# Diagonal weight matrices moved from ScalarE to VectorE, and the one-row-per-token table fetches redistributed between the SP and Activation queues

A Trainium2 kernel in raw Bass, reviewed for correctness before it was run.

## The reference

~~~python
import numpy as np
import jax
import jax.numpy as jnp
def _softmax(x, axis=-1):
    return jax.nn.softmax(x, axis=axis)
def _gelu(x):
    return jax.nn.gelu(x, approximate=True)
def _silu(x):
    return jax.nn.silu(x)
def _sigmoid(x):
    return jax.nn.sigmoid(x)
def _layernorm(x, axis=-1, eps=1e-05):
    m = jnp.mean(x, axis=axis, keepdims=True)
    v = jnp.var(x, axis=axis, keepdims=True)
    return (x - m) / jnp.sqrt(v + eps)
def _scatter_add(tgt, idx, src, axis=0):
    return tgt.at[idx].add(src)
def _segment_sum(src, seg, n):
    return jax.ops.segment_sum(src, seg, n)
kernel_name = 'mk_adj_ffn_d1_adj_r2_6849b8'
def setup_inputs(seed: int=0):
    np.random.seed(seed)
    _w = jnp.asarray
    def _rec_inputs():
        import jax
        import jax.numpy as jnp
        _gk = jax.random.key(seed)
        x = -0.0002928 + 1 * jax.random.normal(jax.random.fold_in(_gk, 1), (8, 1024, 128), jnp.float32)
        _a = jax.random.bernoulli(jax.random.fold_in(_gk, 2), 0.0078125, (1024, 1024))
        _a = jnp.logical_or(_a, jnp.swapaxes(_a, -1, -2))
        _a = jnp.logical_or(_a, jnp.eye(1024, dtype=bool))
        adj = _a.astype(jnp.int32)
        return (x, adj)
    x, adj = _rec_inputs()
    def _L0_gnn_setup():
        import jax, jax.numpy as jnp
        import numpy as np
        ALPHA = 0.2
        key = jax.random.key(seed)
        k1, k2, k3, k4 = jax.random.split(key, 4)
        B, N, Din, Dout = (8, 1024, 128, 128)
        h = jax.random.normal(k1, (B, N, Din), dtype=jnp.float32)
        adj = jax.random.randint(k2, (N, N), 0, 2, dtype=jnp.int32)
        w_bound = float(np.sqrt(6.0 / (Din + Dout)))
        a_bound = float(np.sqrt(6.0 / (2 * Dout + 1)))
        W = jax.random.uniform(k3, (Din, Dout), dtype=jnp.float32, minval=-w_bound, maxval=w_bound)
        a = jax.random.uniform(k4, (2 * Dout, 1), dtype=jnp.float32, minval=-a_bound, maxval=a_bound)
        return {'h': h, 'adj': adj, 'W': W, 'a': a}
    _L0_gnn_all = _L0_gnn_setup()
    _L0_gnn_in = {k: v for k, v in _L0_gnn_all.items() if k in ('W', 'a')}
    del _L0_gnn_all
    def _L0_ffn_setup():
        import jax, jax.numpy as jnp
        import numpy as np
        DIM = 128
        HEADS = 8
        NUM_KEYS = 128
        NUM_KV = NUM_KEYS ** 2
        PK_TOPK = 16
        FINAL_TOPK = 16
        DIM_KEY = DIM // 2
        P = 2
        def _pk(x, Wq_pk, pk_keys):
            b, n, _ = x.shape
            q = (x @ Wq_pk).reshape(b, n, P, HEADS, DIM_KEY).transpose(2, 0, 1, 3, 4)
            sim = jnp.einsum('pbnhd,pkhd->pbnhk', q, pk_keys)
            scores, idx = jax.lax.top_k(sim, PK_TOPK)
            idx0 = idx[0]
            idx1 = idx[1] * NUM_KEYS
            index = (idx0[..., :, None] + idx1[..., None, :]).reshape(b, n, HEADS, PK_TOPK * PK_TOPK)
            score = (scores[0][..., :, None] + scores[1][..., None, :]).reshape(b, n, HEADS, PK_TOPK * PK_TOPK)
            final_scores, pk_idx = jax.lax.top_k(score, FINAL_TOPK)
            final_indices = jnp.take_along_axis(index, pk_idx, axis=-1)
            final_scores = jax.nn.softmax(final_scores, axis=-1)
            return (final_scores, final_indices)
        key = jax.random.key(seed)
        ks = jax.random.split(key, 7)
        b, n = (2, 512)
        std = 0.02
        x = jax.random.normal(ks[0], (b, n, DIM), dtype=jnp.float32)
        Wq_pk = jax.random.normal(ks[1], (DIM, P * HEADS * DIM_KEY), dtype=jnp.float32) * std
        pk_keys = jax.random.normal(ks[2], (P, NUM_KEYS, HEADS, DIM_KEY), dtype=jnp.float32) * std
        Wq = jax.random.normal(ks[3], (DIM, HEADS * DIM), dtype=jnp.float32) * std
        keys_table = jax.random.normal(ks[4], (NUM_KV * HEADS, DIM), dtype=jnp.float32) * std
        values_table = jax.random.normal(ks[5], (NUM_KV * HEADS, DIM), dtype=jnp.float32) * std
        Wo = jax.random.normal(ks[6], (DIM * HEADS, DIM), dtype=jnp.float32) * std
        return {'x': x, 'Wq_pk': Wq_pk, 'pk_keys': pk_keys, 'Wq': Wq, 'keys_table': keys_table, 'values_table': values_table, 'Wo': Wo}
    _L0_ffn_all = _L0_ffn_setup()
    _L0_ffn_in = {k: v for k, v in _L0_ffn_all.items() if k in ('Wq_pk', 'pk_keys', 'Wq', 'keys_table', 'values_table', 'Wo')}
    del _L0_ffn_all
    return {'x': x, 'adj': adj, 'L0_gnn_W': _L0_gnn_in['W'], 'L0_gnn_a': _L0_gnn_in['a'], 'L0_ffn_Wq_pk': _L0_ffn_in['Wq_pk'], 'L0_ffn_pk_keys': _L0_ffn_in['pk_keys'], 'L0_ffn_Wq': _L0_ffn_in['Wq'], 'L0_ffn_keys_table': _L0_ffn_in['keys_table'], 'L0_ffn_values_table': _L0_ffn_in['values_table'], 'L0_ffn_Wo': _L0_ffn_in['Wo']}
def reference(x, adj, L0_gnn_W, L0_gnn_a, L0_ffn_Wq_pk, L0_ffn_pk_keys, L0_ffn_Wq, L0_ffn_keys_table, L0_ffn_values_table, L0_ffn_Wo):
    import jax
    import jax.numpy as jnp
    def _L0_gnn_ref(h, adj, W, a):
        import jax, jax.numpy as jnp
        import numpy as np
        ALPHA = 0.2
        Wh = jnp.matmul(h, W)
        D = W.shape[1]
        e_src = jnp.matmul(Wh, a[:D])
        e_dst = jnp.matmul(Wh, a[D:])
        e = e_src + jnp.swapaxes(e_dst, 1, 2)
        e = jnp.where(e > 0, e, ALPHA * e)
        mask = (adj > 0)[None, :, :]
        e = jnp.where(mask, e, -jnp.inf)
        alpha_w = jax.nn.softmax(e, axis=-1)
        h_prime = jnp.matmul(alpha_w, Wh)
        return jax.nn.elu(h_prime)
    def _L0_ffn_ref(x, Wq_pk, pk_keys, Wq, keys_table, values_table, Wo):
        import jax, jax.numpy as jnp
        import numpy as np
        DIM = 128
        HEADS = 8
        NUM_KEYS = 128
        NUM_KV = NUM_KEYS ** 2
        PK_TOPK = 16
        FINAL_TOPK = 16
        DIM_KEY = DIM // 2
        P = 2
        def _pk(x, Wq_pk, pk_keys):
            b, n, _ = x.shape
            q = (x @ Wq_pk).reshape(b, n, P, HEADS, DIM_KEY).transpose(2, 0, 1, 3, 4)
            sim = jnp.einsum('pbnhd,pkhd->pbnhk', q, pk_keys)
            scores, idx = jax.lax.top_k(sim, PK_TOPK)
            idx0 = idx[0]
            idx1 = idx[1] * NUM_KEYS
            index = (idx0[..., :, None] + idx1[..., None, :]).reshape(b, n, HEADS, PK_TOPK * PK_TOPK)
            score = (scores[0][..., :, None] + scores[1][..., None, :]).reshape(b, n, HEADS, PK_TOPK * PK_TOPK)
            final_scores, pk_idx = jax.lax.top_k(score, FINAL_TOPK)
            final_indices = jnp.take_along_axis(index, pk_idx, axis=-1)
            final_scores = jax.nn.softmax(final_scores, axis=-1)
            return (final_scores, final_indices)
        b, n, d = x.shape
        q = (x @ Wq).reshape(b, n, HEADS, DIM) * DIM ** (-0.5)
        kv_scores, indices = _pk(x, Wq_pk, pk_keys)
        offsets = jnp.arange(HEADS, dtype=indices.dtype) * NUM_KV
        ind = indices + offsets[None, None, :, None]
        k = jnp.einsum('bnhk,bnhkd->bnhd', kv_scores, keys_table[ind])
        v = jnp.einsum('bnhk,bnhkd->bnhd', kv_scores, values_table[ind])
        sim = jnp.einsum('bihd,bjhd->bhij', q, k)
        neg = -jnp.finfo(sim.dtype).max
        causal = jnp.tril(jnp.ones((n, n), dtype=bool))
        sim = jnp.where(causal, sim, neg)
        attn = jax.nn.softmax(sim, axis=-1)
        out = jnp.einsum('bhij,bjhd->bhid', attn, v)
        out = out.transpose(0, 2, 1, 3).reshape(b, n, HEADS * DIM)
        return out @ Wo
    x = x + _L0_gnn_ref(_layernorm(x, axis=-1), adj, L0_gnn_W, L0_gnn_a)
    x = x + _L0_ffn_ref(_layernorm(x, axis=-1), L0_ffn_Wq_pk, L0_ffn_pk_keys, L0_ffn_Wq, L0_ffn_keys_table, L0_ffn_values_table, L0_ffn_Wo)
    return x
_drawn_inputs = setup_inputs
def setup_inputs(seed=0):
    import zlib
    import numpy as np
    out = dict(_drawn_inputs(seed))
    spreads = {}
    factors = {'L0_ffn_Wq_pk': 8.0,
     'L0_ffn_pk_keys': 8.0,
     'L0_ffn_Wq': 64.0,
     'L0_ffn_keys_table': 64.0,
     'L0_ffn_values_table': 8.0,
     'L0_ffn_Wo': 8.0}
    for name, (base, spread) in spreads.items():
        noise = np.random.default_rng([zlib.crc32(name.encode()), seed]).standard_normal(out[name].shape)
        drawn = base * np.exp(spread * noise) if base else spread * noise
        out[name] = jnp.asarray(drawn.astype(out[name].dtype))
    for name, factor in factors.items():
        out[name] = (out[name] * factor).astype(out[name].dtype)
    return out
~~~

## The kernel before

This version passed the check below.

Parts that the change does not touch are left out, as marked.

~~~python
from contextlib import ExitStack
import concourse.bass as bass
from concourse import mybir
ALU = mybir.AluOpType
ACT = mybir.ActivationFunctionType
F32 = mybir.dt.float32
BF16 = mybir.dt.bfloat16
I32 = mybir.dt.int32
U32 = mybir.dt.uint32
U8 = mybir.dt.uint8
AX_X = mybir.AxisListType.X
P = 128
BATCH = 8
N = 1024
TILES = N // P
HEADS = 8
DK = 64
TOPK = 16
NUM_KV = P * P
KV = 2 * P
KV_BYTES = 4 * KV
RING = 4
UNITS = TILES
PE_ROWS = 8
EPS = 1e-5
ALPHA = 0.2
EDGE = 256
LEAD = 2
SUMMED = UNITS - LEAD
FAR = (3, 7)
NEAR = (0, 4)
SETS = FAR + NEAR
NEAR_UNITS = 4
FAR_ROW = TOPK - 1
LOADED = 32
HIDDEN = 8
BIG = 1e30
TAKEN = -3e38
STAIRS = [(0, 1, 16), (1, 1, 8), (2, 2, 5), (4, 4, 3), (8, 8, 1)]
CAND = sum(i * j for _, i, j in STAIRS)
def gat_and_product_key_attention(nc, x, adj, W, WT, a, WqpkT, keysT, Wq, table, Wo, out):
    with ExitStack() as ctx:
        def sb(name, shape, dt=F32):
            return ctx.enter_context(nc.sbuf_tensor(name, shape, dt))
        def bank(name, shape):
            return ctx.enter_context(nc.psum_tensor(name, shape, F32))
        def sem(name):
            return ctx.enter_context(nc.semaphore(name))
        ident = sb("ident", [P, P])
        causal = sb("causal", [P, P])
        rank_u = sb("rank_u", [P, CAND], U32)
# ... lines 52 to 194 left out
        HALVES = [1 + (t >= 4) for t in range(TILES)]
        HALVES_ALL = sum(HALVES)
# ... lines 197 to 204 left out
        def _(sp):
# ... lines 206 to 214 left out
            def stores(b):
                for t in range(TILES):
                    sp.wait_ge(y_added, b * HEADS * UNITS + (HEADS - 1) * UNITS + t + 1)
                    sp.sem_inc(sp_mark, 1)
                    src = acc[:, bass.ds(b % 2, 1), t * P:(t + 1) * P].rearrange("p o n -> p (o n)")
                    dst_ = out[bass.ds(b, 1), t * P:(t + 1) * P, :].rearrange("o p n -> (o p) n")
                    sp.dma_start(dst_, src).then_inc(out_dma, 16)
            def load(b):
                sp.wait_ge(g_xn, b * TILES)
                sp.sem_inc(sp_mark, 1)
                sp.dma_start(xin[:], x[bass.ds(b, 1)].rearrange("o (t p) d -> (o p) t d", p=P)) \
                    .then_inc(x_dma, 16)
            def far_begin(n, i):
                sp.wait_ge(idx_ready, n * UNITS + SETS[i] + 1)
                sp.sem_inc(sp_mark, 1)
                with nc.allow_non_contiguous_dma(reason="one table address of each token"):
                    sp.dma_start(far_row[0:1, i, :], far_at[:, i:i + 1]).then_inc(far_row_dma[i], 16)
            def far_fetch(n, i, stop=P):
                sp.wait_ge(far_row_dma[i], n * 16)
                sp.sem_inc(sp_mark, 1)
                if not (isinstance(n, int) and n == 1):
                    sp.wait_ge(rows_summed, (n - 1) * UNITS + SETS[i] + 1)
                    sp.sem_inc(sp_mark, 1)
                for q in range(0, stop, LOADED):
                    _, at = nc.values_load_multi_w_load_instructions(
                        far_row[0:1, i, q:q + LOADED], engines=[mybir.EngineType.SP],
                        min_val=0, max_val=(HEADS * NUM_KV - 1) * KV_BYTES,
                        skip_runtime_bounds_check_because="made of two positions below 128 and a head below 8")
                    for j in range(LOADED):
                        sp.dma_start(far[q + j:q + j + 1, i, :].bitcast(U8), table_bytes[bass.ds(at[j], KV_BYTES)]) \
                            .then_inc(far_dma[i], 16)
            last_set = len(FAR) - 1
            def far_sets(n, sets, final=False):
                for i in sets:
                    if i < last_set:
                        far_begin(n, i + 1)
                    elif not final:
                        far_begin(n + 1, 0)
                    far_fetch(n, i)
            def turn(b):
                far_sets((b + 1) * HEADS, range(0, last_set))
                stores(b)
                far_sets((b + 1) * HEADS, range(last_set, last_set + 1))
            load(1)
            far_begin(1, last_set + 1)
            far_fetch(1, last_set + 1)
            far_begin(1, 0)
            far_begin(1, last_set + 2)
            far_fetch(1, 0)
            far_begin(1, 1)
            far_fetch(1, last_set + 2, P - LOADED)
            far_begin(2, 0)
            far_fetch(1, 1)
            with sp.Fori(2, HEADS) as h:
                far_sets(h, range(len(FAR)))
            with sp.Fori(0, BATCH - 2) as b:
                load(b + 2)
                turn(b)
                with sp.Fori(1, HEADS) as h:
                    far_sets((b + 1) * HEADS + h, range(len(FAR)))
            turn(BATCH - 2)
            with sp.Fori(1, HEADS - 1) as h:
                far_sets((BATCH - 1) * HEADS + h, range(len(FAR)))
            far_sets(BATCH * HEADS - 1, range(len(FAR)), True)
            stores(BATCH - 1)
            sp.wait_ge(out_dma, BATCH * TILES * 16)
        @block.gpsimd
        def _(pool):
            nc.gpsimd.memset(ident[:], 0.0).then_inc(consts, 1)
            nc.gpsimd.memset(causal[:], 0.0).then_inc(consts, 1)
            nc.gpsimd.iota(rank_u[:], pattern=[[1, CAND]], base=0, channel_multiplier=0).then_inc(consts, 1)
            for h in range(HEADS):
                nc.gpsimd.memset(head_row[:, h:h + 1], float(h * NUM_KV)).then_inc(consts, 1)
            pool.wait_ge(consts, 3 + HEADS)
            nc.gpsimd.affine_select(out=ident[:], in_=ident[:], compare_op=ALU.not_equal, fill=1.0,
                                    base=0, pattern=[[-1, P]], channel_multiplier=1).then_inc(consts, 1)
            nc.gpsimd.affine_select(out=causal[:], in_=causal[:], compare_op=ALU.is_ge, fill=-BIG,
                                    base=0, pattern=[[-1, P]], channel_multiplier=1).then_inc(consts, 1)
            def gathers(t, first=False):
                for k in range(TOPK if first or t not in SETS else FAR_ROW):
                    pool.indirect_dma_start(
                        out=ring[:, t % RING, k, :], out_offset=None, in_=table,
                        in_offset=bass.IndirectOffsetOnAxis(ap=idx[:, t, k:k + 1], axis=0)) \
                        .then_inc(pe_rows_dma[t] if k < PE_ROWS else dve_rows_dma[t], 16)
            for t in range(UNITS):
                pool.wait_ge(idx_ready, t + 1)
                if t == 0:
                    pool.wait_ge(pk_mm, 4)
                if t >= RING:
                    pool.wait_ge(rows_summed, t - RING + 1)
                gathers(t, True)
            with pool.Fori(1, BATCH * HEADS) as n:
                for t in range(UNITS):
                    pool.wait_ge(idx_ready, n * UNITS + t + 1)
                    pool.wait_ge(rows_summed, n * UNITS + t - RING + 1)
                    pool.sem_inc(pool_mark, 1)
                    gathers(t)
        @block.scalar
        def _(act):
# ... lines 314 to 339 left out
            def graph_keep(bn, it, g):
                act.wait_ge(g_xnT, g + 1)
                act.sem_inc(act_mark, 1)
                nc.scalar.copy(xnT[:, bass.ds(bn % 2, 1), bass.ds(it * P, P)].rearrange("p o n -> p (o n)"),
                               ps_t[:, 1, :]).then_inc(g_xnT_copied, 1)
            def choose_begin(b, a_unit, t):
                if not isinstance(a_unit, int) or a_unit >= 2:
                    act.wait_ge(q_mm, a_unit - 1)
                act.wait_ge(g_xnT_copied, b * TILES + t + 1)
                act.sem_inc(act_mark, 1)
                nc.scalar.copy(xt[:, t % 2, :],
                               xnT[:, bass.ds(b % 2, 1), t * P:(t + 1) * P].rearrange("p o n -> p (o n)")) \
                    .then_inc(xt_copied, 1)
            def choose_query(a_unit, t):
                act.wait_ge(q_mm, a_unit + 1)
                nc.scalar.mul(qT[:, t * P:(t + 1) * P], ps_t[:, 2, :], float(P) ** -0.5).then_inc(q_copied, 1)
            def choose_softmax(a_unit):
                act.wait_ge(top_ready, a_unit + 1)
                nc.scalar.activation(ew[:], top[:], ACT.Exp, bias=ntop[:, 0:1],
                                     accum_out=ewsum[:, 0:1]).then_inc(exp_top, 1)
            def query_weights(h, heads_done):
                act.wait_ge(q_mm, heads_done * UNITS)
                act.sem_inc(act_mark, 1)
                nc.scalar.copy(wq_cur[:], wq[:, bass.ds(h, 1), :].rearrange("p o n -> p (o n)")) \
                    .then_inc(wq_copied, 1)
            def diagonals(n, t):
                act.wait_ge(pw_mm, n * UNITS + t)
                act.wait_ge(wgt_ready, n * UNITS + t + 1)
                for k in range(PE_ROWS):
                    nc.scalar.mul(diag[:, k, :], ident[:], wgt[:, t, k:k + 1]).then_inc(diag_ready, 1)
            def attend_begin(n, t):
                act.wait_ge(k_tp, n * UNITS + t + 1)
                nc.scalar.copy(kT[:, t * P:(t + 1) * P], ps_t[:, 0, :]).then_inc(k_copied, 1)
            def attend_exp(n, t):
                cols = (t + 1) * P
                act.wait_ge(max_ready, n * UNITS + t + 1)
                nc.scalar.activation(prob[:, 0:cols], ps_s[:, 0:cols], ACT.Exp, bias=nmax[:, 0:1],
                                     accum_out=psum_row[:, 0:1]).then_inc(p_exp, 1)
            def attend_turned(n, t):
                cols = (t + 1) * P
                for c in range(HALVES[t]):
                    m = min(512, cols - 512 * c)
                    act.wait_ge(p_tp, halves(n, t) + c + 1)
                    nc.scalar.copy(probT[:, c * 512:c * 512 + m], ps_p[:, c, 0:m]).then_inc(p_copied, 1)
            def attend_out(n, t):
                act.wait_ge(o_mm, n * UNITS + t + 1)
                nc.scalar.copy(oT[:], oT_ps).then_inc(o_copied, 1)
            def near_begin(n, i):
                act.wait_ge(idx_ready, n * UNITS + SETS[i] + 1)
                act.sem_inc(act_mark, 1)
                with nc.allow_non_contiguous_dma(reason="one table address of each token"):
                    act.dma_start(far_row[0:1, i, :], far_at[:, i:i + 1]).then_inc(far_row_dma[i], 16)
            def near_load(n, i, part):
                if part in (0, NEAR_UNITS - 1):
                    act.wait_ge(far_row_dma[i], n * 16)
                    act.sem_inc(act_mark, 1)
                    act.wait_ge(rows_summed, (n - 1) * UNITS + SETS[i] + 1)
                    act.sem_inc(act_mark, 1)
                q = part * LOADED
                _, at = nc.values_load_multi_w_load_instructions(
                    far_row[0:1, i, q:q + LOADED], engines=[mybir.EngineType.Activation],
                    min_val=0, max_val=(HEADS * NUM_KV - 1) * KV_BYTES,
                    skip_runtime_bounds_check_because="made of two positions below 128 and a head below 8")
                return at
            def near_rows(i, part, at, rows):
                for j in rows:
                    q = part * LOADED + j
                    act.dma_start(far[q:q + 1, i, :].bitcast(U8), table_bytes[bass.ds(at[j], KV_BYTES)]) \
                        .then_inc(far_dma[i], 16)
            act.wait_ge(aux_mm, 1)
            nc.scalar.copy(w_ext[:, P:P + 1], wh_ps[:, 0:1]).then_inc(aux_copied, 1)
            nc.scalar.copy(w_dst[:], wh_ps[:, 1:P + 1]).then_inc(aux_copied, 1)
            projection(0)
            for g in range(4):
                act.wait_ge(pk_mm, g + 1)
                nc.scalar.copy(pk[:].rearrange("p h s n -> p (h s n)")[:, g * 512:(g + 1) * 512],
                               ps_s[:, g % 2 * 512:(g % 2 + 1) * 512]).then_inc(pk_copied, 1)
            act.wait_ge(in_dma, 4 * 16)
            nc.scalar.copy(wq_cur[:], wq[:, 0, :]).then_inc(wq_copied, 1)
            graph_exp(0)
            graph_copy(0)
            for it in range(TILES):
                if it >= LEAD:
                    diagonals(0, it - LEAD)
                graph_elu(it)
                graph_sqrt(it)
                graph_keep(0, it, it)
                choose_begin(0, it, it)
                choose_query(it, it)
                if it < TILES - 1:
                    graph_exp(it + 1)
                    graph_copy(it + 1)
                choose_softmax(it)
            choose_begin(0, UNITS, 0)
            diagonals(0, SUMMED)
            query_weights(1, 1)
            def head(b, h, n, graph, ahead, first=False):
                if ahead and not first:
                    query_weights((h + 1) % HEADS, n + 1)
                for t in range(UNITS):
                    g = n + TILES
                    behind = (n, t - 1) if t else (n - 1, UNITS - 1)
                    if graph and t == 4:
                        graph_elu(g)
                    if graph and t == 5:
                        graph_sqrt(g)
                    if t or not first:
                        attend_exp(*behind)
                    if graph and t == 6:
                        graph_keep(b + 1, h, g)
                    if ahead and t in (1, 1 + NEAR_UNITS) and not first:
                        near_begin(n + 1, len(FAR) + t // NEAR_UNITS)
                    if ahead:
                        t1 = (t + 1) % UNITS
                        n1 = n + 1 + (t + 1) // UNITS
                        choose_begin(n1 // HEADS if graph else BATCH - 1, n1 * UNITS + t1, t1)
                    if t or not first:
                        attend_turned(*behind)
                    if ahead:
                        choose_softmax((n + 1) * UNITS + t)
                    attend_begin(n, t)
                    if t < UNITS - 1:
                        if not first or t + 1 > SUMMED:
                            diagonals(n, t + 1)
                    elif ahead:
                        diagonals(n + 1, 0)
                    fetch = not first and (ahead or t == 0)
                    if fetch:
                        near = len(FAR) + (t - 1) % UNITS // NEAR_UNITS
                        part = (t - 1) % NEAR_UNITS
                        at = near_load(n + 1 if t else n, near, part)
                        near_rows(near, part, at, range(0, HIDDEN))
                    if t or not first:
                        attend_out(*behind)
                    if ahead:
                        choose_query((n + 1) * UNITS + t, t)
                    if graph and t == 1:
                        graph_exp(g)
                    if graph and t == 2:
                        graph_copy(g)
                    if fetch:
                        near_rows(near, part, at, range(HIDDEN, LOADED))
                if not ahead:
                    attend_exp(n, UNITS - 1)
                    attend_turned(n, UNITS - 1)
                    attend_out(n, UNITS - 1)
            projection(1)
            head(0, 0, 0, True, True, True)
            with act.Fori(1, HEADS) as h:
                head(0, h, h, True, True)
            with act.Fori(1, BATCH - 1) as b:
                projection(b + 1)
                with act.Fori(0, HEADS) as h:
                    head(b, h, b * HEADS + h, True, True)
            last = BATCH - 1
            with act.Fori(0, HEADS - 1) as h:
                head(last, h, last * HEADS + h, False, True)
            head(last, HEADS - 1, BATCH * HEADS - 1, False, False)
        @block.tensor
        def _(pe):
            def projection(bn):
                if not isinstance(bn, int):
                    pe.wait_ge(p_copied, halves((bn - 1) * HEADS, 0) - HALVES[-1])
                elif bn:
                    pe.wait_ge(g_tp_copied, 2 * TILES)
                for c in range(2):
                    pe.wait_ge(hn_ready, TILES * bn + 4 * c + 4)
                    for j in range(4):
                        t = 4 * c + j
                        ins = nc.tensor.transpose(ps_p[:, c, j * P:(j + 1) * P], hn[:, t * P:(t + 1) * P], ident[:])
                    ins.then_inc(hn_tp, 1)
                pe.wait_ge(hnT_copied, 2 * bn + 2)
                if isinstance(bn, int) and bn == 0:
                    pe.wait_ge(aux_copied, 2)
                for t in range(TILES):
                    if t >= 2:
                        pe.wait_ge(wh_copied, TILES * bn + t - 1)
                    nc.tensor.matmul(ps_p[:, t % 2, 0:P + 1], hnT[:, t * P:(t + 1) * P], w_ext[:],
                                     start=True, stop=True).then_inc(wh_mm, 1)
                pe.wait_ge(wh_copied, TILES * (bn + 1))
                for c in range(2):
                    nc.tensor.matmul(ps_p[:, c, :], w_dst[:], hnT[:, c * 512:(c + 1) * 512],
                                     start=True, stop=True).then_inc(dst_mm, 1)
            def graph_transposes(g):
                pe.wait_ge(g_exp, g + 1)
# ... lines 525 to 537 left out
            def graph_turn(g, queries):
                pe.wait_ge(g_xn, g + 1)
                pe.wait_ge(g_xnT_copied, g)
                pe.wait_ge(q_copied, queries)
                nc.tensor.transpose(ps_t[:, 1, :], xn[:], ident[:]).then_inc(g_xnT, 1)
            def similarities(h, a_unit, t):
                pe.wait_ge(xt_copied, a_unit + 1)
                pe.wait_ge(sim_read, a_unit)
                if isinstance(a_unit, int) and a_unit == 0:
                    pe.wait_ge(pk_copied, 4)
                nc.tensor.matmul(ps_sim, xt[:, t % 2, :],
                                 pk[:, bass.ds(h, 1), :, :].rearrange("p o s n -> p (o s n)"),
                                 start=True, stop=True).then_inc(sim_mm, 1)
            def query(a_unit, t):
                pe.wait_ge(q_copied, a_unit)
                pe.wait_ge(wq_copied, heads_made[0])
                nc.tensor.matmul(ps_t[:, 2, :], wq_cur[:], xt[:, t % 2, :], start=True, stop=True) \
                    .then_inc(q_mm, 1)
            heads_made = [1]
            def weigh(n, t, graph):
                u = n * UNITS + t
                pe.wait_ge(pe_rows_dma[t], (n + 1) * PE_ROWS * 16)
                pe.wait_ge(diag_ready, (u + 1) * PE_ROWS)
                pe.wait_ge(rows_summed, u)
                if t == 4 and graph:
                    pe.wait_ge(g_neg, n + TILES + 1)
                for k in range(PE_ROWS):
                    ins = nc.tensor.matmul(pw_ps, diag[:, k, :], ring[:, t % RING, k, :],
                                           start=(k == 0), stop=(k == PE_ROWS - 1))
                ins.then_inc(pw_mm, 1)
            def turn_keys(n, t):
                u = n * UNITS + t
                pe.wait_ge(rows_summed, u + 1)
                pe.wait_ge(q_copied, min((n + 1) * UNITS + t, BATCH * HEADS * UNITS) if isinstance(n, int)
                           else (n + 1) * UNITS + t)
                if t == 6:
                    pe.wait_ge(g_xnT_copied, graph_rows[0])
                nc.tensor.transpose(ps_t[:, 0, :], kv[:, t, 0:P], ident[:]).then_inc(k_tp, 1)
            def scores(n, t):
                u = n * UNITS + t
                if isinstance(n, int) and u == 0:
                    pe.wait_ge(g_neg, TILES)
                pe.wait_ge(k_copied, u + 1)
# ... lines 581 to 583 left out
                for c in range(HALVES[t]):
                    m = min(512, cols - 512 * c)
                    nc.tensor.matmul(ps_s[:, c * 512:c * 512 + m], q, kT[:, c * 512:c * 512 + m],
                                     start=True, stop=(c < HALVES[t] - 1))
                nc.tensor.matmul(ps_s[:, t * P:cols], ident[:], causal[:], start=False, stop=True) \
                    .then_inc(s_mm, 1)
# ... lines 590 to 612 left out
            def attend_out(h, n, t):
                pe.wait_ge(o_copied, n * UNITS + t + 1)
                nc.tensor.matmul(y_ps, oT[:], wo[:, bass.ds(h, 1), :].rearrange("p o n -> p (o n)"),
                                 start=True, stop=True).then_inc(y_mm, 1)
            graph_rows = [None]
            pe.wait_ge(w_dma, 3 * 16)
            pe.wait_ge(a_ready, 2)
            nc.tensor.matmul(wh_ps, w_t[:], a_ext[:], start=True, stop=True).then_inc(aux_mm, 1)
            pe.wait_ge(consts, 5 + HEADS)
            projection(0)
# ... lines 623 to 634 left out
            for it in range(TILES):
# ... lines 636 to 640 left out
                if it < TILES - 1:
                    graph_transposes(it + 1)
                    graph_sum(0, it + 1, ps_s)
            pe.wait_ge(rows_summed, SUMMED)
            similarities(1, UNITS, 0)
            def head(b, h, n, graph, ahead, first=False):
                heads_made[0] = n + 2
                batch_made[0] = b + 2 if graph else BATCH
# ... lines 649 to 695 left out
        def _(dve):
# ... lines 697 to 707 left out
            def projection(bn):
# ... lines 709 to 714 left out
                after(c)
                nc.vector.tensor_scalar(mv[:, :, 1], mv[:, :, 1], EPS, None, ALU.add).then_inc(hvar, 1)
                dve.wait_ge(hstd, bn + 1)
                c = step(nc.vector.reciprocal(rstd[:], rstd[:]))
                after(c)
                dve.wait_ge(g_mm, TILES * bn)
                for t in range(TILES):
                    nc.vector.tensor_scalar(hn[:, t * P:(t + 1) * P], xin[:, t, :], mv[:, t, 0:1],
                                            rstd[:, t:t + 1], ALU.subtract, ALU.mult).then_inc(hn_ready, 1)
            def graph_edges(bn, it, g):
                src = wh[:, bass.ds(it, 1), P:P + 1].rearrange("p o n -> p (o n)")
# ... lines 726 to 741 left out
                for q in range(0, N, EDGE):
                    nc.vector.scalar_tensor_tensor(
                        out=edge[:, q:q + EDGE], in0=edge[:, q:q + EDGE], scalar=ALPHA, in1=edge[:, q:q + EDGE],
                        op0=ALU.mult, op1=ALU.max).then_inc(g_edge, 1)
            def graph_elu(it, g, place):
                dve.wait_ge(g_exp, g + 1)
# ... lines 748 to 751 left out
                after(c)
                nc.vector.tensor_scalar(hneg[:], hp[:], 0.0, None, ALU.min).then_inc(g_neg, 1)
                xrow = xin[:, bass.ds(it, 1), :].rearrange("p o n -> p (o n)")
                c = step(nc.vector.scalar_tensor_tensor(out=x1[:], in0=hp[:], scalar=0.0, in1=xrow,
                                                        op0=ALU.max, op1=ALU.add))
                after(c)
            def graph_out(bn, it, g, first):
                dve.wait_ge(g_elu, g + 1)
                c = step(nc.vector.scalar_tensor_tensor(out=x1[:], in0=hneg[:], scalar=-1.0, in1=x1[:],
# ... lines 761 to 770 left out
                after(c)
                nc.vector.tensor_scalar(row[:, R_STD:R_STD + 1], gmv[:, 1:2], EPS, None, ALU.add).then_inc(g_var, 1)
            def graph_norm(g):
                dve.wait_ge(g_std, g + 1)
# ... lines 775 to 777 left out
                nc.vector.tensor_scalar(xn[:], x1[:], gmv[:, 0:1], row[:, R_RSTD:R_RSTD + 1],
                                        ALU.subtract, ALU.mult).then_inc(g_xn, 1)
            row_sum = [0]
            def add_row(n, t, k):
                w = wgt[:, t, k:k + 1]
                rows = ring[:, t % RING, k, :]
                if k == FAR_ROW and t in SETS and not (isinstance(n, int) and n == 0):
                    rows = far[:, SETS.index(t), :]
                    dve.wait_ge(far_dma[SETS.index(t)], P * 16)
                    dve.sem_clear(far_dma[SETS.index(t)])
                if k == PE_ROWS:
                    row_sum[0] = step(nc.vector.tensor_scalar(ps_part, rows, w, None, ALU.mult))
                    return
                after(row_sum[0])
                row_sum[0] = step(nc.vector.scalar_tensor_tensor(
                    out=part[:] if k == TOPK - 1 else ps_part, in0=rows, scalar=w, in1=ps_part,
                    op0=ALU.mult, op1=ALU.add))
            def sum_rows(n, t):
                dve.wait_ge(pw_mm, n * UNITS + t + 1)
                if t == 0:
                    dve.wait_ge(o_mm, n * UNITS)
                after(row_sum[0])
                nc.vector.tensor_tensor(kv[:, t, :], part[:], pw_ps, ALU.add).then_inc(rows_summed, 1)
            def no_row(n, t, k):
                pass
            def choose_sets(h, t, a_unit):
                sim = [ps_sim[:, s * P:(s + 1) * P] for s in range(2)]
                dve.wait_ge(sim_mm, a_unit + 1)
                dve.sem_inc(dve_mark, 1)
                m = [step(nc.vector.max(side[:, s, 0, 0:8], sim[s])) for s in range(2)]
                for s in range(2):
                    after(m[s])
                    m[s] = step(nc.vector.match_replace(left[:, s, :], side[:, s, 0, 0:8], sim[s], TAKEN))
                for s in range(2):
                    step(nc.vector.max_index(sidx[:, s, 0:8], side[:, s, 0, 0:8], sim[s]))
                for s in range(2):
                    after(m[s])
                    m[s] = step(nc.vector.max(side[:, s, 0, 8:16], left[:, s, :]))
# ... lines 816 to 818 left out
                after(m[0])
                hrow = head_row[:, bass.ds(h, 1)]
                c = step(nc.vector.tensor_scalar(side[:, 0, 1, :], sidx[:, 0, :], hrow, None, ALU.add))
                after(m[1])
                nc.vector.tensor_scalar(side[:, 1, 1, :], sidx[:, 1, :], float(P), None, ALU.mult) \
                    .then_inc(sim_read, 1)
                return c
            def choose_sums(n, t, a_unit, c, add):
                add(n, t, PE_ROWS)
                add(n, t, PE_ROWS + 1)
                dve.wait_ge(sim_read, a_unit + 1)
                after(c)
# ... lines 831 to 848 left out
                after(c)
                nc.vector.tensor_scalar(ntop[:], top[:, 0:1], -1.0, None, ALU.mult).then_inc(top_ready, 1)
                c = step(nc.vector.max_index(pos[:, 8:16], top[:, 8:16], cleft[:]))
                add(n, t, PE_ROWS + 6)
# ... lines 853 to 868 left out
            def weights(t, a_unit):
                dve.wait_ge(exp_top, a_unit + 1)
                c = step(nc.vector.reciprocal(ewsum[:, 1:2], ewsum[:, 0:1]))
                after(c)
                nc.vector.tensor_scalar(wgt[:, t, :], ew[:], ewsum[:, 1:2], None, ALU.mult).then_inc(wgt_ready, 1)
            dve.wait_ge(consts, 5 + HEADS)
            step(nc.vector.tensor_copy(rank[:], rank_u[:]))
            step(nc.vector.memset(row[:], 0.0))
            dve.wait_ge(w_dma, 3 * 16)
            nc.vector.tensor_copy(a_ext[:, 0:1], a_sb[:, 0:1]).then_inc(a_ready, 1)
            nc.vector.tensor_copy(a_ext[:, 1:P + 1], a_sb[:, 1:2].broadcast_to([P, P])).then_inc(a_ready, 1)
            projection(0)
            dve.wait_ge(adj_dma, 16)
            for t in range(TILES):
                c = step(nc.vector.tensor_scalar(mask[:, t, :], mask[:, t, :].bitcast(I32), 0, -BIG,
                                                 ALU.is_le, ALU.mult))
            after(c)
            graph_edges(0, 0, 0)
            for it in range(TILES):
                graph_elu(it, it, ps_s)
                graph_out(0, it, it, True)
                graph_norm(it)
                if it < TILES - 1:
                    graph_edges(0, it + 1, it + 1)
                c = choose_sets(0, it, it)
                if it >= LEAD:
                    dve.wait_ge(dve_rows_dma[it - LEAD], (TOPK - PE_ROWS) * 16)
                    c = choose_sums(0, it - LEAD, it, c, add_row)
                    sum_rows(0, it - LEAD)
                else:
                    c = choose_sums(0, it, it, c, no_row)
                choose_rows(it, it, c)
                weights(it, it)
            clear_steps()
            def row_max(n, t):
                dve.wait_ge(s_mm, n * UNITS + t + 1)
                nc.vector.tensor_reduce(nmax[:], ps_s[:, 0:(t + 1) * P], AX_X, ALU.max, negate=True) \
                    .then_inc(max_ready, 1)
            def add_head(b, n, t):
                u = n * UNITS + t
                dve.wait_ge(p_exp, u + 1)
                c = step(nc.vector.reciprocal(rz[:], psum_row[:]))
                after(c)
                dve.wait_ge(y_mm, u + 1)
                place = acc[:, bass.ds(b % 2, 1), t * P:(t + 1) * P].rearrange("p o n -> p (o n)")
                nc.vector.scalar_tensor_tensor(out=place, in0=y_ps, scalar=rz[:, 0:1], in1=place,
                                               op0=ALU.mult, op1=ALU.add).then_inc(y_added, 1)
            def head(b, h, n, graph, ahead, first=False):
                for t in range(UNITS):
                    a_unit = (n + 1) * UNITS + t
                    if ahead:
                        c = choose_sets((h + 1) % HEADS, t, a_unit)
                    if t == 0 and not first:
                        weights(UNITS - 1, a_unit - 1)
                    if t and ahead:
                        weights(t - 1, a_unit - 1)
                    if t >= 2:
                        add_head(b, n, t - 2)
                    elif not first:
                        add_head((n - 1) // HEADS, n - 1, UNITS - 2 + t)
                    if t:
                        row_max(n, t - 1)
                    elif not first:
                        row_max(n - 1, UNITS - 1)
                    dve.wait_ge(dve_rows_dma[t], gathered(n, t))
                    if first and t < SUMMED:
                        c = choose_sums(n, t, a_unit, c, no_row)
                        choose_rows(t, a_unit, c)
                    elif ahead:
                        c = choose_sums(n, t, a_unit, c, add_row)
                        sum_rows(n, t)
                        choose_rows(t, a_unit, c)
                    else:
                        dve.wait_ge(sim_mm, BATCH * HEADS * UNITS + 1)
                        for k in range(PE_ROWS, TOPK):
                            add_row(n, t, k)
                        sum_rows(n, t)
                    if graph:
                        g = n + TILES
                        if t == 0:
                            graph_edges(b + 1, h, g)
                        if t == 3:
                            graph_elu(h, g, wh_ps)
                        if t == 4:
                            graph_out(b + 1, h, g, first)
                        if t == 5:
                            graph_norm(g)
                if not ahead:
                    add_head(b, n, UNITS - 2)
                    row_max(n, UNITS - 1)
                    add_head(b, n, UNITS - 1)
                clear_steps()
            projection(1)
            head(0, 0, 0, True, True, True)
            with dve.Fori(1, HEADS) as h:
                head(0, h, h, True, True)
            with dve.Fori(1, BATCH - 1) as b:
                projection(b + 1)
                clear_steps()
                with dve.Fori(0, HEADS) as h:
                    head(b, h, b * HEADS + h, True, True)
            last = BATCH - 1
            with dve.Fori(0, HEADS - 1) as h:
                head(last, h, last * HEADS + h, False, True)
            head(last, HEADS - 1, BATCH * HEADS - 1, False, False)
def kernel(x, adj, L0_gnn_W, L0_gnn_a, L0_ffn_Wq_pk, L0_ffn_pk_keys, L0_ffn_Wq, L0_ffn_keys_table,
           L0_ffn_values_table, L0_ffn_Wo):
# ... lines 976 to 979 left out
    W = f(L0_gnn_W)
# ... lines 981 to 990 left out
    for name, v in ins.items():
        v = np.ascontiguousarray(v)
        arrays[f"in_{name}"] = v
        args.append(nc.dram_tensor(f"in_{name}", v.shape, mybir.dt.from_np(v.dtype), kind="ExternalInput").ap())
    args.append(nc.dram_tensor("out_x", (BATCH, N, P), F32, kind="ExternalOutput").ap())
# ... lines 996 to 998 left out
~~~

## The change

The change takes load off the Pool queue's indirect gathers by fetching the sixteenth row of five tiles per head, rather than four, with plain per-token DMAs. SP fetches tiles 1 and 6 and half of tile 3; the Activation queue fetches tiles 0 and 4 and the other half of tile 3. To make room on ScalarE, the eight scaled identities that TensorE uses to weigh the first eight rows are built by one broadcast VectorE multiply right after each `sum_rows`. The batch load and the output stores on SP are interleaved with the fetches so that no set waits behind them.

~~~diff
--- before.py
+++ after.py
@@ -26,12 +26,16 @@
 ALPHA = 0.2
 EDGE = 256
 LEAD = 2
 SUMMED = UNITS - LEAD
-FAR = (3, 7)
-NEAR = (0, 4)
-SETS = FAR + NEAR
-NEAR_UNITS = 4
+SETS = (1, 6, 0, 4, 3)
+SP_ORDER = (0, 4, 1)
+SP_STOP = {0: P, 4: 64, 1: P}
+SP_FIRST_ORDER = (2, 0, 4, 1)
+NEAR_BEGIN = {1: 2, 5: 3}
+NEAR_PARTS = {1: (2, 0, (20, 20)), 2: (2, 40, (20, 20)), 3: (2, 80, (24, 24)), 4: (4, 64, (32,)),
+              5: (3, 0, (20, 20)), 6: (3, 40, (20, 20)), 7: (3, 80, (24, 24)), 0: (4, 96, (32,))}
+FIRST_PARTS = (4, 5, 6, 7)
 FAR_ROW = TOPK - 1
 LOADED = 32
 HIDDEN = 8
 BIG = 1e30
@@ -228,55 +232,53 @@
                 sp.wait_ge(idx_ready, n * UNITS + SETS[i] + 1)
                 sp.sem_inc(sp_mark, 1)
                 with nc.allow_non_contiguous_dma(reason="one table address of each token"):
                     sp.dma_start(far_row[0:1, i, :], far_at[:, i:i + 1]).then_inc(far_row_dma[i], 16)
-            def far_fetch(n, i, stop=P):
+            def far_fetch(n, i):
                 sp.wait_ge(far_row_dma[i], n * 16)
                 sp.sem_inc(sp_mark, 1)
                 if not (isinstance(n, int) and n == 1):
                     sp.wait_ge(rows_summed, (n - 1) * UNITS + SETS[i] + 1)
                     sp.sem_inc(sp_mark, 1)
-                for q in range(0, stop, LOADED):
+                for q in range(0, SP_STOP.get(i, P), LOADED):
                     _, at = nc.values_load_multi_w_load_instructions(
                         far_row[0:1, i, q:q + LOADED], engines=[mybir.EngineType.SP],
                         min_val=0, max_val=(HEADS * NUM_KV - 1) * KV_BYTES,
                         skip_runtime_bounds_check_because="made of two positions below 128 and a head below 8")
                     for j in range(LOADED):
                         sp.dma_start(far[q + j:q + j + 1, i, :].bitcast(U8), table_bytes[bass.ds(at[j], KV_BYTES)]) \
                             .then_inc(far_dma[i], 16)
-            last_set = len(FAR) - 1
-            def far_sets(n, sets, final=False):
-                for i in sets:
-                    if i < last_set:
-                        far_begin(n, i + 1)
-                    elif not final:
-                        far_begin(n + 1, 0)
+            def far_sets(n, order, follows):
+                for j, i in enumerate(order):
+                    if j + 1 < len(order):
+                        far_begin(n, order[j + 1])
+                    elif follows is not None:
+                        far_begin(n + 1, follows)
                     far_fetch(n, i)
-            def turn(b):
-                far_sets((b + 1) * HEADS, range(0, last_set))
+            def turn(b, more):
+                n = (b + 1) * HEADS
+                far_begin(n, SP_ORDER[1])
+                far_fetch(n, SP_ORDER[0])
+                if more:
+                    load(b + 2)
+                far_begin(n, SP_ORDER[2])
+                far_fetch(n, SP_ORDER[1])
+                far_begin(n + 1, SP_ORDER[0])
                 stores(b)
-                far_sets((b + 1) * HEADS, range(last_set, last_set + 1))
+                far_fetch(n, SP_ORDER[2])
             load(1)
-            far_begin(1, last_set + 1)
-            far_fetch(1, last_set + 1)
-            far_begin(1, 0)
-            far_begin(1, last_set + 2)
-            far_fetch(1, 0)
-            far_begin(1, 1)
-            far_fetch(1, last_set + 2, P - LOADED)
-            far_begin(2, 0)
-            far_fetch(1, 1)
+            far_begin(1, SP_FIRST_ORDER[0])
+            far_sets(1, SP_FIRST_ORDER, SP_ORDER[0])
             with sp.Fori(2, HEADS) as h:
-                far_sets(h, range(len(FAR)))
+                far_sets(h, SP_ORDER, SP_ORDER[0])
             with sp.Fori(0, BATCH - 2) as b:
-                load(b + 2)
-                turn(b)
+                turn(b, True)
                 with sp.Fori(1, HEADS) as h:
-                    far_sets((b + 1) * HEADS + h, range(len(FAR)))
-            turn(BATCH - 2)
+                    far_sets((b + 1) * HEADS + h, SP_ORDER, SP_ORDER[0])
+            turn(BATCH - 2, False)
             with sp.Fori(1, HEADS - 1) as h:
-                far_sets((BATCH - 1) * HEADS + h, range(len(FAR)))
-            far_sets(BATCH * HEADS - 1, range(len(FAR)), True)
+                far_sets((BATCH - 1) * HEADS + h, SP_ORDER, SP_ORDER[0])
+            far_sets(BATCH * HEADS - 1, SP_ORDER, None)
             stores(BATCH - 1)
             sp.wait_ge(out_dma, BATCH * TILES * 16)
         @block.gpsimd
         def _(pool):
@@ -361,13 +363,8 @@
                 act.wait_ge(q_mm, heads_done * UNITS)
                 act.sem_inc(act_mark, 1)
                 nc.scalar.copy(wq_cur[:], wq[:, bass.ds(h, 1), :].rearrange("p o n -> p (o n)")) \
                     .then_inc(wq_copied, 1)
-            def diagonals(n, t):
-                act.wait_ge(pw_mm, n * UNITS + t)
-                act.wait_ge(wgt_ready, n * UNITS + t + 1)
-                for k in range(PE_ROWS):
-                    nc.scalar.mul(diag[:, k, :], ident[:], wgt[:, t, k:k + 1]).then_inc(diag_ready, 1)
             def attend_begin(n, t):
                 act.wait_ge(k_tp, n * UNITS + t + 1)
                 nc.scalar.copy(kT[:, t * P:(t + 1) * P], ps_t[:, 0, :]).then_inc(k_copied, 1)
             def attend_exp(n, t):
@@ -388,24 +385,23 @@
                 act.wait_ge(idx_ready, n * UNITS + SETS[i] + 1)
                 act.sem_inc(act_mark, 1)
                 with nc.allow_non_contiguous_dma(reason="one table address of each token"):
                     act.dma_start(far_row[0:1, i, :], far_at[:, i:i + 1]).then_inc(far_row_dma[i], 16)
-            def near_load(n, i, part):
-                if part in (0, NEAR_UNITS - 1):
+            def near_load(n, i, q, rows, waits):
+                if waits:
                     act.wait_ge(far_row_dma[i], n * 16)
                     act.sem_inc(act_mark, 1)
-                    act.wait_ge(rows_summed, (n - 1) * UNITS + SETS[i] + 1)
-                    act.sem_inc(act_mark, 1)
-                q = part * LOADED
+                    if not (isinstance(n, int) and n == 1):
+                        act.wait_ge(rows_summed, (n - 1) * UNITS + SETS[i] + 1)
+                        act.sem_inc(act_mark, 1)
                 _, at = nc.values_load_multi_w_load_instructions(
-                    far_row[0:1, i, q:q + LOADED], engines=[mybir.EngineType.Activation],
+                    far_row[0:1, i, q:q + rows], engines=[mybir.EngineType.Activation],
                     min_val=0, max_val=(HEADS * NUM_KV - 1) * KV_BYTES,
                     skip_runtime_bounds_check_because="made of two positions below 128 and a head below 8")
                 return at
-            def near_rows(i, part, at, rows):
-                for j in rows:
-                    q = part * LOADED + j
-                    act.dma_start(far[q:q + 1, i, :].bitcast(U8), table_bytes[bass.ds(at[j], KV_BYTES)]) \
+            def near_rows(i, q, at):
+                for j, offset in enumerate(at):
+                    act.dma_start(far[q + j:q + j + 1, i, :].bitcast(U8), table_bytes[bass.ds(offset, KV_BYTES)]) \
                         .then_inc(far_dma[i], 16)
             act.wait_ge(aux_mm, 1)
             nc.scalar.copy(w_ext[:, P:P + 1], wh_ps[:, 0:1]).then_inc(aux_copied, 1)
             nc.scalar.copy(w_dst[:], wh_ps[:, 1:P + 1]).then_inc(aux_copied, 1)
@@ -418,10 +414,8 @@
             nc.scalar.copy(wq_cur[:], wq[:, 0, :]).then_inc(wq_copied, 1)
             graph_exp(0)
             graph_copy(0)
             for it in range(TILES):
-                if it >= LEAD:
-                    diagonals(0, it - LEAD)
                 graph_elu(it)
                 graph_sqrt(it)
                 graph_keep(0, it, it)
                 choose_begin(0, it, it)
@@ -430,9 +424,8 @@
                     graph_exp(it + 1)
                     graph_copy(it + 1)
                 choose_softmax(it)
             choose_begin(0, UNITS, 0)
-            diagonals(0, SUMMED)
             query_weights(1, 1)
             def head(b, h, n, graph, ahead, first=False):
                 if ahead and not first:
                     query_weights((h + 1) % HEADS, n + 1)
@@ -446,10 +439,10 @@
                     if t or not first:
                         attend_exp(*behind)
                     if graph and t == 6:
                         graph_keep(b + 1, h, g)
-                    if ahead and t in (1, 1 + NEAR_UNITS) and not first:
-                        near_begin(n + 1, len(FAR) + t // NEAR_UNITS)
+                    if ahead and t in NEAR_BEGIN and not (first and t not in FIRST_PARTS):
+                        near_begin(n + 1, NEAR_BEGIN[t])
                     if ahead:
                         t1 = (t + 1) % UNITS
                         n1 = n + 1 + (t + 1) // UNITS
                         choose_begin(n1 // HEADS if graph else BATCH - 1, n1 * UNITS + t1, t1)
@@ -457,19 +450,13 @@
                         attend_turned(*behind)
                     if ahead:
                         choose_softmax((n + 1) * UNITS + t)
                     attend_begin(n, t)
-                    if t < UNITS - 1:
-                        if not first or t + 1 > SUMMED:
-                            diagonals(n, t + 1)
-                    elif ahead:
-                        diagonals(n + 1, 0)
-                    fetch = not first and (ahead or t == 0)
+                    fetch = t in FIRST_PARTS if first else ahead or t == 0
                     if fetch:
-                        near = len(FAR) + (t - 1) % UNITS // NEAR_UNITS
-                        part = (t - 1) % NEAR_UNITS
-                        at = near_load(n + 1 if t else n, near, part)
-                        near_rows(near, part, at, range(0, HIDDEN))
+                        near, start, loads = NEAR_PARTS[t]
+                        at = near_load(n + 1 if t else n, near, start, loads[0], True)
+                        near_rows(near, start, at[:HIDDEN])
                     if t or not first:
                         attend_out(*behind)
                     if ahead:
                         choose_query((n + 1) * UNITS + t, t)
@@ -477,9 +464,13 @@
                         graph_exp(g)
                     if graph and t == 2:
                         graph_copy(g)
                     if fetch:
-                        near_rows(near, part, at, range(HIDDEN, LOADED))
+                        near_rows(near, start + HIDDEN, at[HIDDEN:])
+                        start += loads[0]
+                        for rows in loads[1:]:
+                            near_rows(near, start, near_load(n + 1 if t else n, near, start, rows, False))
+                            start += rows
                 if not ahead:
                     attend_exp(n, UNITS - 1)
                     attend_turned(n, UNITS - 1)
                     attend_out(n, UNITS - 1)
@@ -556,9 +547,9 @@
             heads_made = [1]
             def weigh(n, t, graph):
                 u = n * UNITS + t
                 pe.wait_ge(pe_rows_dma[t], (n + 1) * PE_ROWS * 16)
-                pe.wait_ge(diag_ready, (u + 1) * PE_ROWS)
+                pe.wait_ge(diag_ready, u + 1)
                 pe.wait_ge(rows_summed, u)
                 if t == 4 and graph:
                     pe.wait_ge(g_neg, n + TILES + 1)
                 for k in range(PE_ROWS):
@@ -799,8 +790,14 @@
                 after(row_sum[0])
                 nc.vector.tensor_tensor(kv[:, t, :], part[:], pw_ps, ALU.add).then_inc(rows_summed, 1)
             def no_row(n, t, k):
                 pass
+            def diagonals(n, t):
+                dve.wait_ge(pw_mm, n * UNITS + t)
+                dve.wait_ge(wgt_ready, n * UNITS + t + 1)
+                nc.vector.tensor_tensor(diag[:], ident[:].unsqueeze(1).broadcast_to([P, PE_ROWS, P]),
+                                        wgt[:, t, 0:PE_ROWS].unsqueeze(2).broadcast_to([P, PE_ROWS, P]),
+                                        ALU.mult).then_inc(diag_ready, 1)
             def choose_sets(h, t, a_unit):
                 sim = [ps_sim[:, s * P:(s + 1) * P] for s in range(2)]
                 dve.wait_ge(sim_mm, a_unit + 1)
                 dve.sem_inc(dve_mark, 1)
@@ -898,8 +895,10 @@
                 else:
                     c = choose_sums(0, it, it, c, no_row)
                 choose_rows(it, it, c)
                 weights(it, it)
+                if it >= LEAD - 1:
+                    diagonals(0, it + 1 - LEAD)
             clear_steps()
             def row_max(n, t):
                 dve.wait_ge(s_mm, n * UNITS + t + 1)
                 nc.vector.tensor_reduce(nmax[:], ps_s[:, 0:(t + 1) * P], AX_X, ALU.max, negate=True) \
@@ -936,14 +935,17 @@
                         choose_rows(t, a_unit, c)
                     elif ahead:
                         c = choose_sums(n, t, a_unit, c, add_row)
                         sum_rows(n, t)
+                        diagonals(n if t < UNITS - 1 else n + 1, (t + 1) % UNITS)
                         choose_rows(t, a_unit, c)
                     else:
                         dve.wait_ge(sim_mm, BATCH * HEADS * UNITS + 1)
                         for k in range(PE_ROWS, TOPK):
                             add_row(n, t, k)
                         sum_rows(n, t)
+                        if t < UNITS - 1:
+                            diagonals(n, t + 1)
                     if graph:
                         g = n + TILES
                         if t == 0:
                             graph_edges(b + 1, h, g)
~~~

## The check

The check is the build for the chip, then a run in the instruction-level simulator with its race detector on. The run must end, and the outputs must be finite and agree with the reference within bounds. The ways it can end:

A. it passes
B. a data race: two accesses to the same memory (SBUF, PSUM or DRAM) that nothing orders, a PSUM bank conflict among them
C. a semaphore race: a wait that different increments can meet, or an increment or clear that is not ordered with a wait and can change what the wait sees
D. deadlock or hang: instructions wait on each other for ever, whether the build finds the cycle, the simulator stops, or the run times out
E. NaN or inf turns up in an output or on the way
F. wrong values: finite, but they differ from the reference by more than the check allows
G. a read of memory that was never written or still holds another tile's data, or an access out of bounds
H. the build refuses the kernel: no space, an operand or instruction that the hardware rules do not allow, or a check of the builder such as low-precision accumulation
I. the chip stops the program with an error

## The review, before the run

**Diagonals: counts.**
- The prologue runs `diagonals(0, it + 1 - LEAD)` for it = 1..7, so tiles 0..6 of head 0.
- Head 0 adds (0,7) at t=6 and (1,0) at t=7. Its earlier tiles take the `first and t < SUMMED` branch, which has none.
- Heads 1..62 add eight each and head 63 adds seven: 7+2+496+7 = 512.
- `weigh` waits `diag_ready, u + 1` and the increment is now one per unit, so the counts agree.

**Diagonals: ordering.**
- `diag` is overwritten only after `dve.wait_ge(pw_mm, n * UNITS + t)`. The preceding `sum_rows` already waited for that value, so it adds no new blocking edge.
- The Trainium skill's page "VectorE: DVE Perf Modes" says a same-engine read-after-write still needs a semaphore. `wgt_ready` supplies it.
- One case is tile 7. `weights(UNITS - 1, …)` runs at t=0 of head n and `diagonals(n, 7)` at t=6.
- `wgt[:, t]` is next rewritten at t+1, after `sum_rows(n, t)`, which waits on `pw_mm` and so on `diag_ready`.

**Diagonals: shapes.** `ident` becomes [P,1,P] and `wgt` [P,8,1], both broadcast to [P,8,P], in fp32. The products equal the old ones.

**Lost ScalarE ordering.** PE and DVE used to learn of ACT's progress through `diag_ready`.
- In steady state ACT's `k_tp` wait already implies the `pw_mm` and `wgt_ready` waits that were removed.
- The shown consumers of ACT results carry their own waits: `k_copied`, `q_copied`, `p_copied`, `o_copied`, `exp_top`, `p_exp`.
- `ew` is reused only after `top_ready`, which follows the earlier `weights` on DVE.

**Fetch coverage (set → tile: 0→1, 1→6, 2→0, 3→4, 4→3).**
- Sets 0 and 1: SP, 128 rows each.
- Set 4: SP rows 0..63, ACT 64..95 at t=4 of the head before, ACT 96..127 at t=0 of the head itself.
- Sets 2 and 3: ACT, 40+40+48 rows.
- For n=1, SP fetches set 2 whole. ACT in head 0 does only t=4..7 (`FIRST_PARTS`), and head 1 at t=0 finishes set 4.
- Head 63 still does its t=0 part. Every `far_dma[i]` therefore gets exactly 128 completions of 16, matching `P * 16`.

**Clear and reuse of `far`.** `sem_clear` precedes the `rows_summed` increment. Both SP and ACT wait on `rows_summed` before refilling; n=1 skips the wait because head 0 reads only `ring`.

**`far_row` shared by two readers.** `far_begin(n+1, 4)` waits for `idx_ready` of unit (n+1,3). DVE issues that after `sum_rows(n,3)`, which waits for all 128 rows, so ACT's address loads are done. The same chain protects `far_at`. SP or ACT begins each set once per n, so `far_row_dma[i]` reaches n*16.

**Deadlock.**
- The SP steady order is begin 4, fetch 0, begin 1, fetch 4, begin (n+1, 0), fetch 1.
- Begin (n+1,0) needs DVE at t=1 of head n, which needs only sets 2 and 0. Fetch 1 is needed only at t=6.
- In `turn`, `far_begin(n, 4)` precedes `load`. This matters because ACT at t=4 of head n-1 waits for that row while `load` waits for `g_xn` from DVE at t=5.
- `load` still comes before anything that needs DVE head n, so `projection` gets its data.
- `stores(b)` needs `add_head` of DVE head n at t=1, already implied by begin (n+1,0). `graph_out` reuses the accumulator only at t=4.

**Registers.** ACT loads 20, 24 or 32 values, never more than the old 32 at once.

**Least trust.** The fifth set, in code that is not shown. It adds 1 KiB for `far` and 0.5 KiB for `far_row` per partition, in a kernel that already holds a 64 KiB ring and a 32 KiB mask. The Trainium skill's "SBUF — State Buffer" gives about 208 KiB usable; my rough tally is near 200. The hidden allocations and `gathered` must also be sized from `SETS`. A hidden PE access that relied on ACT's old place in the chain is the next worry.

Chances: A 83%, B 5%, C 2%, D 3%, E 0.5%, F 1%, G 1%, H 4%, I 0.5%.

Forecast: A

## The result

The version passed the check. It also gave the right result on a Trainium2 chip.

## An earlier try

An earlier version of this change deadlocked:

~~~text
DeadlockException: Deadlock detected!
simulate(): machine quiescent with 13 timeline(s) still parked — deadlock:
  core 0 I-10147: parked on SemWait { wait: SyncWait { sync_type: semaphore, id: 125, ant_name: Some("far_row_dma3"), wait_mode: sem_ge_reg, wait_value: None, wait_reg: Some("Activation_tmp_9632") }, receive_overhead_ns: 4 }
  core 0 I-14605: parked on DeviceAcquire { device: Engine { engine: PE, component: WAIT_STAGE }, role: OTHER, parts: DeviceParts { mask: 65535, mode: 0 } }
  core 0 I-14605: parked on SemWait { wait: SyncWait { sync_type: semaphore, id: 181, ant_name: Some("o_copied"), wait_mode: sem_ge_reg, wait_value: None, wait_reg: Some("PE_tmp_14499") }, receive_overhead_ns: 29 }
  core 0 I-14608: parked on DeviceAcquire { device: Engine { engine: PE, component: WAIT_STAGE }, role: OTHER, parts: DeviceParts { mask: 65535, mode: 0 } }
  core 0 I-18387: parked on SemWait { wait: SyncWait { sync_type: semaphore, id: 182, ant_name: Some("y_mm"), wait_mode: sem_ge_reg, wait_value: None, wait_reg: Some("DVE_tmp_18099") }, receive_overhead_ns: 7 }
[cut]
~~~

From that version to this one:

~~~diff
--- before.py
+++ after.py
@@ -248,35 +248,39 @@
                         sp.dma_start(far[q + j:q + j + 1, i, :].bitcast(U8), table_bytes[bass.ds(at[j], KV_BYTES)]) \
                             .then_inc(far_dma[i], 16)
             def far_sets(n, order, follows):
                 for j, i in enumerate(order):
                     if j + 1 < len(order):
                         far_begin(n, order[j + 1])
                     elif follows is not None:
                         far_begin(n + 1, follows)
                     far_fetch(n, i)
-            def turn(b):
+            def turn(b, more):
                 n = (b + 1) * HEADS
                 far_begin(n, SP_ORDER[1])
                 far_fetch(n, SP_ORDER[0])
+                if more:
+                    load(b + 2)
+                far_begin(n, SP_ORDER[2])
+                far_fetch(n, SP_ORDER[1])
+                far_begin(n + 1, SP_ORDER[0])
                 stores(b)
-                far_sets(n, SP_ORDER[1:], SP_ORDER[0])
+                far_fetch(n, SP_ORDER[2])
             load(1)
             far_begin(1, SP_FIRST_ORDER[0])
             far_sets(1, SP_FIRST_ORDER, SP_ORDER[0])
             with sp.Fori(2, HEADS) as h:
                 far_sets(h, SP_ORDER, SP_ORDER[0])
             with sp.Fori(0, BATCH - 2) as b:
-                load(b + 2)
-                turn(b)
+                turn(b, True)
                 with sp.Fori(1, HEADS) as h:
                     far_sets((b + 1) * HEADS + h, SP_ORDER, SP_ORDER[0])
-            turn(BATCH - 2)
+            turn(BATCH - 2, False)
             with sp.Fori(1, HEADS - 1) as h:
                 far_sets((BATCH - 1) * HEADS + h, SP_ORDER, SP_ORDER[0])
             far_sets(BATCH * HEADS - 1, SP_ORDER, None)
             stores(BATCH - 1)
             sp.wait_ge(out_dma, BATCH * TILES * 16)
         @block.gpsimd
         def _(pool):
             nc.gpsimd.memset(ident[:], 0.0).then_inc(consts, 1)
             nc.gpsimd.memset(causal[:], 0.0).then_inc(consts, 1)
~~~

## Why

The simulator run passed, and the chip gave the right result. The earlier try decides the riskiest place, which is SP's order in `turn`.

**The earlier deadlock, in code order.** Take n = (b+1)*HEADS.
- SP had `load(b + 2)`, then `far_begin(n, SP_ORDER[1])`, which is set 4 (tile 3).
- ACT at t=4 of head n-1 runs `near_load` for set 4. That call comes before `attend_out(*behind)` for tile 3.
- DVE at t=5 of head n-1 runs `add_head` for tile 3, and `graph_norm(g)` comes at the end of the same t.

The waits then close a ring:
- `load` waits for `g_xn` at (b+2)*8. The prologue gives 8 and each graph head gives one, so it needs `graph_norm` of head 8b+7 = n-1.
- DVE does not get there, because `add_head` before it waits for `y_mm`.
- PE's `attend_out` must first see `o_copied`.
- ACT issues that copy only after `near_load`, which waits for the address row.
- SP starts that row only after `load`.

By this count the first trip, b=0 at head 7, already blocks; the tool text names no trip. The text shows ACT parked on `far_row_dma3`, PE on `o_copied` and DVE on `y_mm`, which fits.

The line that names the semaphores is left out. If the 3 is a tile, it is set 4. If it is a set index, ACT itself starts that row at t=5 in `near_begin`, and no printed line would hold it back. The tile reading is therefore an inference. SP's own wait is not among the printed lines.

**Why the new order holds.** `far_begin(n, SP_ORDER[1])` and `far_fetch(n, SP_ORDER[0])` now precede `load(b + 2)`. Neither needs DVE beyond t=3 of head n-1. The two fetches after `load` in `turn` serve DVE inside head n: set 4 at t=3 and set 1 at t=6. The `far_begin(n + 1, SP_ORDER[0])` between them waits for an index that DVE makes at t=1 of head n. ACT reads no row of set 1.

`stores(b)` waits for tile 7 of head n-1, which DVE adds at t=1 of head n. By the printed code, its old place closes no ring. No run moved it alone, so its separate effect is not run.

**Diagonals.** `pe.wait_ge(diag_ready, u + 1)` matches one increment per unit: 7 + 2 + 62*8 + 7 = 512. `dve.wait_ge(pw_mm, n * UNITS + t)` keeps `diag` until the previous `weigh` ends. The wait on `wgt_ready` orders the weights on the same engine. Had the wait stayed `(u + 1) * PE_ROWS`, the first `weigh` would need 8 while `diagonals(0, 1)` needs that `weigh`; this is not run.

**Split set 4.** SP fetches rows 0..63, ACT 64..95 at t=4 of the head before, and ACT 96..127 at t=0. That is 128 completions of 16, the `P * 16` that DVE awaits. `dve.sem_clear` precedes `rows_summed`, and every refill waits for that, except n=1, when head 0 reads no `far` row. A missing part at t=0 would leave the count at 96*16 and stop DVE; this is not run.

**Not settled.** The allocations, the value of `gathered` and parts of PE are left out. The passed build and run cover them without showing why. How much the change saves is not shown.

## On a chip

Here the result reports a right output on a Trainium2 chip, but gives no number of runs. The Trainium skill's page "DMA: Bandwidth & Descriptors" warns that partial counts on a semaphore shared by several DMAs do not tell which data has landed; the code waits for the full `P * 16` before it reads a `far` set.

## The review in hindsight

The forecast was right. The deciding step was: "In `turn`, `far_begin(n, 4)` precedes `load`. This matters because ACT at t=4 of head n-1 waits for that row while `load` waits for `g_xn` from DVE at t=5." The earlier try had that order reversed and deadlocked, with ACT, PE and DVE parked where this ring would leave them, if `far_row_dma3` is set 4's semaphore.

The step stopped short of the full ring. It did not say why DVE at t=5 depends on ACT at t=4. The shown lines give it: `near_load` stands before `attend_out(*behind)` on ACT, and on DVE `add_head(b, n, t - 2)` waits for `y_mm` before `graph_norm(g)`.

One sentence is weaker than it reads: "`graph_out` reuses the accumulator only at t=4". A place in DVE's program does not order it against a store still in flight. The line that would order the two is not among those printed; the evidence for it here is the passed run with the race detector on.

The stated least-trusted place, space for the fifth set, was settled by the build.

## What to carry to other kernels

When one fetch is split between two queues and one queue starts what both read, the second queue now waits behind every wait that the first must pass before that start. Walk each engine in program order up to the new wait, and check that no wait ahead of the start, such as a buffer load waiting for a later stage, depends on the waiter. When many increments become one, recount the producer over every loop, prologue and last trip against the changed threshold.
